# A change to a kernel

A Trainium2 kernel in raw Bass. Each change is traced through the code before it is run; then its result is given, and at the end why.

## The inputs

From the reference program:

~~~python
kernel_name = 'mk_decoder_postln_d2_seqx_r8_ce7ea5'
~~~

The reference program's inputs, by name, type and shape:

~~~text
x: float32 [4, 256, 256]
ctx_512: float32 [4, 256, 64]
L0_attn_Wqkv: float32 [768, 256]
L0_attn_bqkv: float32 [768]
L0_attn_Wout: float32 [256, 256]
L0_attn_bout: float32 [256]
L0_xattn_W_k: float32 [64, 64]
L0_xattn_b_k: float32 [64]
L0_xattn_ln_gamma: float32 [256]
L0_xattn_ln_beta: float32 [256]
L0_ffn_W_g: float32 [1024, 256]
L0_ffn_W_u: float32 [1024, 256]
L0_ffn_W_d: float32 [256, 1024]
L1_attn_wq: float32 [256, 2048]
L1_attn_bq: float32 [2048]
L1_attn_wkv: float32 [256, 1024]
L1_attn_bkv: float32 [1024]
L1_attn_wo: float32 [2048, 256]
L1_xattn_Wq: float32 [256, 256]
L1_xattn_Wkv_expand: float32 [512, 64]
L1_xattn_Wout: float32 [256, 256]
L1_ffn_gate_w: float32 [16, 256]
L1_ffn_expert_bias: float32 [16]
L1_ffn_w_gate: float32 [16, 128, 256]
L1_ffn_w_up: float32 [16, 128, 256]
L1_ffn_w_down: float32 [16, 256, 128]
L1_ffn_sw_gate: float32 [128, 256]
L1_ffn_sw_up: float32 [128, 256]
L1_ffn_sw_down: float32 [256, 128]
~~~

## The kernel

This version passes the check below. Parts that the changes do not touch are left out, as marked.

~~~python
from contextlib import ExitStack
import numpy as np
import concourse.bass as bass
from concourse import mybir
F32 = mybir.dt.float32
BF16 = mybir.dt.bfloat16
U32 = mybir.dt.uint32
ACT = mybir.ActivationFunctionType
ALU = mybir.AluOpType
AX = mybir.AxisListType
P = 128
B, S, D = 4, 256, 256
TILES = B * S // P
C = D // P
NH, HD = 16, 16
G, QPG, DW = 4, 4, 128
L = 64
FF = 1024
E, I, TOPK = 16, 128, 4
EPS_LN, EPS_X, EPS_F = 1e-5, 1e-6, 1e-8
NEG = -1e30
ROUND = 1.5 * 2.0 ** 23
AHEAD = 4
START = 1
UN = 12
UW = 12
N_P, N_PT = 4, 3
class Steps:
    def __init__(self, sem):
        self.sem = sem
    def done(self, u):
        return u + (1 + AHEAD)
    def free(self, u, ring):
        return u + (1 + AHEAD - ring)
class BankUses:
    def __init__(self):
        self.count = [START, START, START]
        self.turn = 0
        self.of = {}
    def take(self, key):
        n = self.turn
        self.of[key] = (n, self.count[n])
        self.count[n] += 1
        self.turn = (n + 1) % 3
        return self.of[key]
def build(nc, t, stop=6):
    ctx = ExitStack()
    with ctx:
        def sb(name, shape, dt=F32):
            return ctx.enter_context(nc.sbuf_tensor(name, shape, dt))
        def sem(name):
            return ctx.enter_context(nc.semaphore(name))
        X = sb("X", [P, TILES, D])
        XT = sb("XT", [P, C, B * S])
# ... lines 55 to 105 left out
        sg = sb("sg", [P, 2, 512])
        pr = sb("pr", [P, 2, 512])
        prT = sb("prT", [P, 4, 512])
        ww = sb("ww", [P, 2560])
        bw = sb("bw", [P, 8])
        bws = sb("bws", [P, 8])
        bvw = sb("bvw", [P, P])
        pes = sb("pes", [P, 2, S])
        peb = sb("peb", [P, 5, S])
        qw = sb("qw", [P, QPG, B * S])
        kw = sb("kw", [P, B * S])
        vw = sb("vw", [P, TILES, DW])
        aw = sb("aw", [P, 2, QPG, S])
        xq = sb("xq", [P, C, D])
        xkv = sb("xkv", [L, 2 * D])
        xo = sb("xo", [P, C, D])
        gw = sb("gw", [P, C, E])
        eb = sb("eb", [P, E])
        we = wqkv[:, :, :]
# ... lines 125 to 132 left out
        cws = sb("cws", [P, TILES, E])
        csum = sb("csum", [P, TILES])
        cinv = sb("cinv", [P, TILES])
        cw = sb("cw", [P, TILES, E])
        cwe = sb("cwe", [P, 2, TILES])
        raw = qw[:, :, :].rearrange("p (u c) n -> p u c n", u=2)
        hid = aw[:, :, :, :].rearrange("p a h n -> p (a h n)").rearrange("p (s n) -> p s n", s=4)
        def bank(name):
            return ctx.enter_context(nc.psum_tensor(name, [P, 512], F32))
        pS = [bank("pS0"), bank("pS1")]
        pT = bank("pT")
        pO = [bank("pO0"), bank("pO1")]
        pG = [bank("pG0"), bank("pG1"), bank("pG2")]
        ld = {k: sem("loaded_" + k) for k in ("x0", "x", "qkv", "a0", "x1", "ctx", "f", "w", "x2", "e",
                                              "wide", "wo", "exp0", "exp1")}
        consts = sem("consts")
        zeroed = sem("zeroed")
        gfull = [sem(f"general{n}_full") for n in range(3)]
        gread = [sem(f"general{n}_read") for n in range(3)]
        k_spread = [[sem(f"keys{j}{tl}_spread") for tl in range(C)] for j in range(2)]
        passed = {e: sem("passed_" + e) for e in ("dve", "pe", "sp")}
        score = Steps(sem("score_done"))
        maxed = Steps(sem("max_done"))
        exped = Steps(sem("exp_done"))
        recip = Steps(sem("recip_done"))
        normed = Steps(sem("norm_done"))
        transp = Steps(sem("transpose_done"))
        copied = Steps(sem("probT_done"))
# ... lines 161 to 173 left out
        e_step = sem("e_step")
        e_gu = Steps(sem("e_gate_up"))
        e_silu = Steps(sem("e_silu"))
        e_h = Steps(sem("e_hidden"))
        e_cw = sem("e_cw")
        stored = sem("stored")
        uses = BankUses()
        LOOP_USES = {3: (0, 16, G), 5: (2, 8, E // 2)}
        base = {}
        def loop_uses(sub, extra=0):
            first, per, count = LOOP_USES[sub]
            base[sub] = list(uses.count)
            for n in range(2):
                uses.count[n] += (first + per * count + extra) // 2
        def gk(sub, i, n):
            first, per, _ = LOOP_USES[sub]
            return i * (per // 2) + (base[sub][n % 2] + (first + n) // 2)
        def g_take(pe, k, n):
            pe.wait_ge(gread[n], k)
            return pG[n]
        def g_wait(eng, k, n):
            eng.wait_ge(gfull[n], k + 1)
            return pG[n]
        def g_result(eng, k, n):
            eng.wait_ge(gread[n], k + 1)
        def full(eng, *key):
            n, k = uses.of[key]
            return g_wait(eng, k, n), n
        def result(eng, *key):
            n, k = uses.of[key]
            g_result(eng, k, n)
        KINDS = (("first", 0), ("second", 0), ("second", 2))
        narrow_units = [(4 * hg + o, kind) for hg in range(4) for kind, o in KINDS]
        wide_units = [(o, kind) for b in range(B) for kind, o in KINDS]
        UNITS_AT = {0: 0, 3: B * UN, 4: B * UN + G * UW}
        OUTS_AT = {0: 0, 3: B * 2, 4: B * 2 + G * 8}
        def by_head(ap, kind):
            return ap.rearrange("p (h k) -> p h k", h=4 if kind == "first" else 2)
        FIRST_STEP = -13
        STEPS_END = {0: (B - 1) * UN + 53, 4: (B - 1) * UN + 22}
        LAST_AT = {0: 50, 4: 20}
        LAST_AT = {0: 50, 4: 20}
        LAST_AT = {0: 50, 4: 20}
        SPREADS = {0: 0, 4: B // 2}
        def tasks(sub, s):
            return [(b, s - UN * b) for b in range(B)]
        def unit(sub, s):
            if 0 <= s < B * UN:
                return s // UN, s % UN, UNITS_AT[sub] + s
            return None
        def f_unit(o, at):
            return (o - at) // 2 if 0 <= o - at < 8 and (o - at) % 2 == 0 else None
        LN_STEPS = [4, 3, 3, 3, 3, 3]
        block = ctx.enter_context(nc.Block())
        @block.tensor
        def _(pe):
# ... lines 230 to 233 left out
            def take(*key):
                n, k = uses.take(key)
                return g_take(pe, k, n), n
            def score_unit(sub, u0, u, b, h0, kind):
                pe.wait_ge(exped.sem, exped.free(u0 + u, 2))
                bank = pS[u % 2]
                v = by_head(bank[:, :], kind)
# ... lines 241 to 255 left out
            def transpose_unit(u0, u):
                pe.wait_ge(normed.sem, normed.done(u0 + u))
                pe.wait_ge(copied.sem, copied.free(u0 + u, 1))
                for q in range(4):
                    a = pe.transpose(pT[:, q * P:(q + 1) * P], prob[:, u % N_P, q * P:(q + 1) * P], ident[:, :])
                a.then_inc(transp.sem, 1)
# ... lines 262 to 278 left out
            def transpose_batch(src, *key):
                bank, n = take(*key)
                for c in range(C):
                    for q in range(2):
                        a = pe.transpose(bank[:, c * S + q * P:c * S + (q + 1) * P], src[:, q, c * P:(c + 1) * P], ident[:, :])
                a.then_inc(gfull[n], 1)
# ... lines 285 to 298 left out
            def project_values(sub, b):
                bank, n = take("v", sub, b)
                for q in range(2):
                    tok = b * S + q * P
                    if sub == 4:
                        a = pe.matmul(bank[:, q * D:(q + 1) * D], cx[:, tok:tok + P], xkv[:, D:2 * D], start=True, stop=True)
                    else:
                        for c in range(C):
                            a = pe.matmul(bank[:, q * D:(q + 1) * D], XT[:, c, tok:tok + P], wqkv[:, c, 2 * D:3 * D],
                                          start=c == 0, stop=c == 1)
                a.then_inc(gfull[n], 1)
            def out_projection(sub, b, wo):
                if sub == 0 and b == 0:
                    pe.wait_ge(ld["a0"], 64)
                pe.wait_ge(oread.sem, oread.done(OUTS_AT[sub] + 2 * b + 1))
                bank, n = take("out", sub, b)
                for q in range(2):
                    for c in range(C):
                        a = pe.matmul(bank[:, q * D:(q + 1) * D], an[:, b % 2, c, q * P:(q + 1) * P], wo[:, c, :],
                                      start=c == 0, stop=c == 1)
                a.then_inc(gfull[n], 1)
# ... lines 320 to 380 left out
            def stream(sub, wo):
                for s in range(FIRST_STEP, STEPS_END[sub]):
                    at = unit(sub, s)
                    if at is not None:
                        b, k, _ = at
                        if k == 0:
                            result(pe, "q", sub, b)
                            result(pe, "v", sub, b)
                        if k in (0, 6):
                            pe.wait_ge(k_spread[b % 2][k // 6], 8 * 16 * (SPREADS[sub] + b // 2 + 1))
                        score_unit(sub, UNITS_AT[sub], s, b, *narrow_units[k])
                    if unit(sub, s - 3) is not None:
                        transpose_unit(UNITS_AT[sub], s - 3)
                    at = unit(sub, s - 4)
                    if at is not None:
                        b, k, _ = at
                        value_unit(sub, UNITS_AT[sub], 2 * b + k // 6, OUTS_AT[sub], s - 4, k % 6 == 0, b, *narrow_units[k])
                    for b, o in tasks(sub, s):
                        if o == -11:
                            if sub == 0:
                                pe.wait_ge(ld["x" if b else "x0"], 16)
                            else:
                                pe.wait_ge(x_done[3], b + 1)
                            transpose_batch(X[:, 2 * b:2 * b + 2, :], "xT", sub, b)
                        if o == -10:
                            project(sub, b, "q")
                        if o == -9:
                            project(sub, b, "k")
                        if o == -8:
                            project_values(sub, b)
                        if o == 17:
                            out_projection(sub, b, wo)
                        if sub == 0 and stop > 1:
                            gated_softmax(b, o)
                        if sub == 0 and stop > 2:
                            feed_forward(b, o)
                        if o == LAST_AT[sub] and stop > (3 if sub == 0 else 5):
                            pe.wait_ge(x_done[2 if sub == 0 else 4], b + 1)
                            transpose_batch(X[:, 2 * b:2 * b + 2, :], "last", sub, b)
# ... lines 420 to 443 left out
            if stop > 3:
# ... lines 445 to 447 left out
                with pe.Fori(0, G) as g:
                    pe.wait_ge(ld["wide"], (g + 1) * 48)
                    for h in range(QPG + 1):
                        for half in range(2):
                            n = 2 * h + half
                            bank = g_take(pe, gk(3, g, n), n % 2)
                            for c in range(C):
                                w = ww[:, c * 512 + h * P:c * 512 + (h + 1) * P] if h < QPG else ww[:, 1024 + c * 256:1024 + c * 256 + P]
                                a = pe.matmul(bank[:, :], w, XT[:, c, half * 512:(half + 1) * 512], start=c == 0, stop=c == 1)
                            a.then_inc(gfull[n % 2], 1)
                    for half in range(2):
                        n = 10 + half
                        bank = g_take(pe, gk(3, g, n), n % 2)
                        for q in range(4):
                            for c in range(C):
                                a = pe.matmul(bank[:, q * P:(q + 1) * P], XT[:, c, (4 * half + q) * P:(4 * half + q + 1) * P],
                                              ww[:, 1024 + c * 256 + P:1024 + (c + 1) * 256], start=c == 0, stop=c == 1)
                        a.then_inc(gfull[n % 2], 1)
                    for n in (10, 11):
                        g_result(pe, gk(3, g, n), n % 2)
                    pe.wait_ge(ld["wo"], (g + 1) * 16)
                    wide_attention(g, ww[:, 1536:2560])
            if stop > 4:
                pe.wait_ge(ld["x2"], 48)
                stream(4, xo)
            if stop > 5:
                pe.wait_ge(ld["e"], 32)
                loop_uses(5, extra=4)
                for b in range(B):
                    result(pe, "last", 4, b)
                for n in (0, 1):
                    bank = g_take(pe, base[5][n], n)
                    for q in range(4):
                        for c in range(C):
                            tile = 4 * n + q
                            a = pe.matmul(bank[:, q * E:(q + 1) * E], XT[:, c, tile * P:(tile + 1) * P], gw[:, c, :],
                                          start=c == 0, stop=c == 1)
                    a.then_inc(gfull[n % 2], 1)
                def gate_up(v, q):
                    s, half = (q // 2) % 2, q % 2
                    pe.wait_ge(e_silu.sem, e_silu.free(v, 2))
                    pe.wait_ge(e_h.sem, e_h.free(v, 2))
                    for u, bank in ((0, pS[half]), (1, (pT, pG[2])[half])):
                        for c in range(C):
                            o = u * D + c * P
                            a = pe.matmul(bank[:, :], we[:, s, o:o + P], XT[:, c, half * 512:(half + 1) * 512], start=c == 0, stop=c == 1)
                    a.then_inc(e_gu.sem, 1)
                def down(i, v, q):
                    pe.wait_ge(e_h.sem, e_h.done(v))
                    for n in (2 * q, 2 * q + 1):
                        bank = g_take(pe, gk(5, i, n), n % 2)
                        for w in range(2):
                            o = (2 * (n % 2) + w) * P
                            a = pe.matmul(bank[:, w * D:(w + 1) * D], hid[:, q % 4, o:o + P], we[:, (q // 2) % 2, 2 * D:3 * D],
                                          start=True, stop=True)
                        a.then_inc(gfull[n % 2], 1)
                with pe.Fori(0, E // 2) as i:
                    for q in range(4 + 1):
                        if q < 4:
                            if q % 2 == 0:
                                pe.wait_ge(ld[f"exp{q // 2}"], (i + 1) * 16)
                            gate_up(i * 4 + q, q)
                        if q >= 1:
                            down(i, i * 4 + (q - 1), q - 1)
                pe.wait_ge(ld["exp0"], (E // 2 + 1) * 16)
                for q in range(2 + 1):
                    if q < 2:
                        gate_up(2 * E + q, q)
                    if q >= 1:
                        down(E // 2, 2 * E + q - 1, q - 1)
        @block.sync
        def _(sp):
            def load(dst, src, key):
                sp.dma_start(dst, src).then_inc(ld[key], 16)
            def spread_keys(sub, b):
                if sub == 4 or b >= 2:
                    last = UNITS_AT[4] + (b - 2) * UN + UN - 1 if sub == 4 and b >= 2 else (
                        B * UN - 1 if sub == 4 else (b - 2) * UN + UN - 1)
                    sp.wait_ge(score.sem, score.done(last))
                sp.wait_ge(zeroed, 2)
                result(sp, "k", sub, b)
                for tl in range(C):
                    for g in range(8):
                        sp.dma_start(kbd[16 * g:16 * g + 16, b % 2, tl, g, :],
                                     qk[16 * g:16 * g + 16, b % 2, 2 + tl, :]).then_inc(k_spread[b % 2][tl], 16)
            def load_group(g):
                load(ww[:, 0:1536], t["wwide"][g, :, 0:1536].rearrange("o p n -> p (o n)"), "wide")
                load(bw[:, :], t["bwide"][g, :, :].rearrange("o p n -> p (o n)"), "wide")
                load(bvw[:, :], t["bvwide"][g, :].rearrange("o n -> (o n)").partition_broadcast(P), "wide")
            def load_group_out(g):
                load(ww[:, 1536:2560], t["wwide"][g, :, 1536:2560].rearrange("o p n -> p (o n)"), "wo")
# ... lines 539 to 567 left out
            if stop > 3:
                with sp.Fori(1, G) as g:
                    sp.wait_ge(gfull[1], gk(3, g, 11) - 7)
                    sp.wait_ge(gread[1], gk(3, g, 11) - 7)
                    sp.sem_inc(passed["sp"], 1)
                    sp.wait_ge(w_bias, g * 2 + START)
                    load_group(bass.ds(g, 1))
                    sp.wait_ge(gfull[1], gk(3, g, 15) - 7)
                    load_group_out(bass.ds(g, 1))
            if stop > 5:
# ... lines 578 to 582 left out
            if stop > 5:
                with sp.Fori(1, E // 2) as i:
                    for s in range(2):
                        sp.wait_ge(gfull[1], gk(5, i, 4 * s + 3) - 3)
                        load(we[:, s, :], t["wexp"][bass.ds(i * 2 + s, 1), :, :].rearrange("o p n -> p (o n)"), f"exp{s}")
                sp.wait_ge(gfull[1], gk(5, E // 2, 3) - 3)
                load(we[:, 0, :], t["wexp"][E, :, :], "exp0")
            sp.wait_ge(x_done[stop - 1], B)
            sp.dma_start(t["out"].rearrange("(t p) d -> p t d", p=P), X[:, :, :]).then_inc(stored, 16)
            sp.wait_ge(stored, 16)
        @block.gpsimd
        def _(pool):
            pool.sem_inc(normed.sem, AHEAD)
            pool.memset(ident[:, :], 0.0).then_inc(consts, 1)
            pool.memset(tri[:, :, :], 0.0).then_inc(consts, 1)
            pool.memset(mhalf[:, :], -0.5).then_inc(consts, 1)
            pool.iota(iota[:, :], pattern=[[1, E]], base=0, channel_multiplier=0,
                      allow_small_or_imprecise_dtypes=True).then_inc(consts, 1)
            pool.wait_ge(consts, 2)
            pool.affine_select(out=ident[:, :], in_=ident[:, :], compare_op=ALU.not_equal, fill=1.0,
                               base=0, pattern=[[-1, P]], channel_multiplier=1).then_inc(consts, 1)
            pool.affine_select(out=tri[:, :, :], in_=tri[:, :, :], compare_op=ALU.is_ge, fill=NEG,
                               base=0, pattern=[[0, 4], [-1, P]], channel_multiplier=1).then_inc(consts, 1)
            pool.wait_ge(consts, 5)
            pool.tensor_copy(identb[:, :], ident[:, :]).then_inc(consts, 1)
            pool.memset(kbd[:, :, :, :, :], 0.0).then_inc(zeroed, 1)
            def norm(u0, u, kind):
                pool.wait_ge(recip.sem, recip.done(u0 + u))
                v = by_head(prob[:, u % N_P, :], kind)
                n = v.shape[1]
                pool.tensor_tensor(v, v, rinv[:, u % N_P, 0:n].unsqueeze(2).broadcast_to(list(v.shape)),
                                   ALU.mult).then_inc(normed.sem, 1)
            def ln_root(sub, b):
                pool.wait_ge(ln_step[sub], (b + 1) * LN_STEPS[sub])
                pool.tensor_tensor(rstd[:, b, :], veps[:, b, :], mhalf[:, 0:2], ALU.pow).then_inc(ln_rstd[sub], 1)
            def stream(sub):
                for s in range(FIRST_STEP, STEPS_END[sub]):
                    for b, o in tasks(sub, s):
                        if sub == 4 and o == -13:
                            ln_root(3, b)
                        if o == 18:
                            ln_root(sub, b)
                        if sub == 0 and stop > 1:
                            if o == 26:
                                pool.wait_ge(x1_step, 9 * b + 3)
                                pool.tensor_tensor(xrs[:, :], xve[:, :], mhalf[:, 0:2], ALU.pow).then_inc(x1_rstd, 1)
                            if o == 29:
                                ln_root(1, b)
                        if sub == 0 and stop > 2:
                            if o == 31:
                                pool.wait_ge(f_step, 11 * b + 3)
                                pool.tensor_tensor(frs[:, :], fve[:, :], mhalf[:, 0:2], ALU.pow).then_inc(f_rstd, 1)
                            if o == 48:
                                ln_root(2, b)
                    at = unit(sub, s - 1)
                    if at is not None:
                        norm(UNITS_AT[sub], s - 1, narrow_units[at[1]][1])
            stream(0)
            if stop > 3:
                with pool.Fori(0, G) as g:
                    for u in range(UW):
                        norm(g * UW + UNITS_AT[3], u, wide_units[u][1])
            if stop == 4:
                for b in range(B):
                    ln_root(3, b)
            if stop > 4:
                stream(4)
            if stop > 5:
                for b in range(B):
                    ln_root(5, b)
        @block.scalar
        def _(act):
            act.sem_inc(exped.sem, AHEAD)
            act.sem_inc(oread.sem, AHEAD)
            act.sem_inc(e_silu.sem, AHEAD)
            act.sem_inc(w_bias, START)
            def exp_unit(u0, u, kind):
                act.wait_ge(maxed.sem, maxed.done(u0 + u))
                act.wait_ge(transp.sem, transp.free(u0 + u, N_P))
                src, dst = by_head(pS[u % 2][:, :], kind), by_head(prob[:, u % N_P, :], kind)
                for h in range(src.shape[1]):
                    e = act.activation(dst[:, h, :], src[:, h, :], ACT.Exp, bias=nmax[:, u % N_P, h:h + 1],
                                       accum_out=rsum[:, u % N_P, h:h + 1])
                e.then_inc(exped.sem, 1)
            def evacuate_out(sub, s):
                at = unit(sub, s)
                if at is None or at[1] % 6 != 5:
                    return
                b, k, u = at
                act.wait_ge(pved.sem, pved.done(u))
                if b >= 2:
                    full(act, "out", sub, b - 2)
                elif sub == 4:
                    full(act, "out", 0, b + 2)
                act.activation(an[:, b % 2, k // 6, :], pO[k // 6][:, 0:S], ACT.Copy).then_inc(oread.sem, 1)
# ... lines 678 to 691 left out
            def key_tiles(sub, b):
                if sub == 4 or b >= 2:
                    for tl in range(C):
                        act.wait_ge(k_spread[b % 2][tl], 8 * 16 * (SPREADS[sub] + b // 2))
                bank, n = full(act, "k", sub, b)
                if sub == 0:
                    for m in range(2):
                        a = act.activation(qk[:, b % 2, 2 + m, :], bank[:, m * S:(m + 1) * S], ACT.Identity,
                                           bias=bqk[:, 2 + m:3 + m])
                else:
                    a = act.activation(qk[:, b % 2, 2:4, :], bank[:, :].rearrange("p (m s) -> p m s", m=2), ACT.Copy)
                a.then_inc(gread[n], 1)
# ... lines 704 to 739 left out
            def sign_weights(s):
                if s == 0:
                    act.wait_ge(ld["f"], 48)
                if s < 4:
                    act.activation(sgu[:, s // 2, s % 2, :], raw[:, s // 2, s % 2, :], ACT.Sign).then_inc(signs, 1)
                else:
                    part = slice(4 * (s - 4), 4 * (s - 3))
                    act.activation(wd[:, part, :], wd[:, part, :], ACT.Sign).then_inc(signs, 1)
            def stream(sub):
                for s in range(FIRST_STEP, STEPS_END[sub]):
                    for b, o in tasks(sub, s):
                        if o == -9:
                            query_tiles(sub, b)
                        if o == -8:
                            key_tiles(sub, b)
                        if sub == 0 and stop > 1:
                            gated_softmax(b, o)
                        if sub == 0 and stop > 2:
                            feed_forward(b, o)
                    if sub == 0 and stop > 2 and 12 <= s < 18:
                        sign_weights(s - 12)
                    at = unit(sub, s)
                    if at is not None:
                        exp_unit(UNITS_AT[sub], s, narrow_units[at[1]][1])
                    evacuate_out(sub, s - 5)
# ... lines 765 to 783 left out
            if stop > 3:
                act.wait_ge(ld["w"], 16)
                with act.Fori(0, G) as g:
                    act.wait_ge(ld["wide"], (g + 1) * 48)
                    act.wait_ge(gread[1], gk(3, g, 9) - 7)
                    act.wait_ge(gread[0], gk(3, g, 8) - 7)
                    act.activation(bws[:, :], bw[:, :], ACT.Copy, scale=DW ** -0.5).then_inc(w_bias, 1)
                    act.wait_ge(w_bias, g * 2 + (START + 1))
                    for h in range(QPG + 1):
# ... lines 793 to 798 left out
            if stop > 5:
                for n in (0, 1):
                    bank = g_wait(act, base[5][n], n)
                    act.activation(sc_[:, 4 * n:4 * (n + 1), :], bank[:, 0:4 * E].rearrange("p (t e) -> p t e", e=E),
                                   ACT.Sigmoid).then_inc(gread[n % 2], 1)
                def silu_unit(v, q):
                    act.wait_ge(e_gu.sem, e_gu.done(v))
                    act.wait_ge(e_h.sem, e_h.free(v, 2))
                    act.activation(sg[:, q % 2, :], pS[q % 2][:, :], ACT.Silu).then_inc(e_silu.sem, 1)
                with act.Fori(0, E // 2) as i:
                    for q in range(4):
                        silu_unit(i * 4 + q, q)
                for q in range(2):
                    silu_unit(2 * E + q, q)
        @block.vector
        def _(dve):
            for st in (maxed, recip, copied, e_h):
                dve.sem_inc(st.sem, AHEAD)
            for st in gread:
                dve.sem_inc(st, START)
            dve.memset(vn[:, :, :, :, :], 0.0).then_inc(zeroed, 1)
            def max_unit(u0, u, kind):
                dve.wait_ge(score.sem, score.done(u0 + u))
                v = by_head(pS[u % 2][:, :], kind)
                dve.reduce_max(nmax[:, u % N_P, 0:v.shape[1]], v, AX.X, negate=True).then_inc(maxed.sem, 1)
            def recip_unit(u0, u, kind):
                dve.wait_ge(exped.sem, exped.done(u0 + u))
                dve.wait_ge(normed.sem, normed.free(u0 + u, N_P))
                n = 4 if kind == "first" else 2
                dve.reciprocal(rinv[:, u % N_P, 0:n], rsum[:, u % N_P, 0:n]).then_inc(recip.sem, 1)
            def copy_unit(u0, u):
                dve.wait_ge(transp.sem, transp.done(u0 + u))
                dve.wait_ge(pved.sem, pved.free(u0 + u, N_PT))
                dve.tensor_copy(probT[:, u % N_PT, :], pT[:, :]).then_inc(copied.sem, 1)
            def ln_stats(sub, b):
                at = b * LN_STEPS[sub] + LN_STEPS[sub] - 3
                if sub > 0:
                    dve.wait_ge(x_done[sub - 1], b + 1)
                if at > 0:
                    dve.wait_ge(ln_step[sub], at)
                for q in range(2):
                    a = dve.bn_stats(stat[:, b, q, :], X[:, 2 * b + q, :])
                a.then_inc(ln_step[sub], 1)
                dve.wait_ge(ln_step[sub], at + 1)
                for q in range(2):
                    a = dve.bn_aggr(mv[:, b, q, :], stat[:, b, q, :])
                a.then_inc(ln_step[sub], 1)
                dve.wait_ge(ln_step[sub], at + 2)
                dve.tensor_scalar(veps[:, b, :], mv[:, b, :, 1], EPS_LN, None, ALU.add).then_inc(ln_step[sub], 1)
            def ln_apply(sub, b):
                dve.wait_ge(ln_rstd[sub], b + 1)
                for q in range(2):
                    a = dve.tensor_scalar(X[:, 2 * b + q, :], X[:, 2 * b + q, :], mv[:, b, q, 0:1], rstd[:, b, q:q + 1],
                                          ALU.subtract, ALU.mult)
                a.then_inc(x_done[sub], 1)
            def add_out(sub, b):
                if sub == 0 and b == 0:
                    dve.wait_ge(ld["a0"], 64)
                    dve.wait_ge(ld["x1"], 48)
                bank, n = full(dve, "out", sub, b)
                xb = X[:, 2 * b:2 * b + 2, :]
                dve.tensor_tensor(xb, bank[:, :].rearrange("p (t d) -> p t d", t=2), xb, ALU.add).then_inc(gread[n], 1)
                result(dve, "out", sub, b)
                if sub == 0:
                    dve.tensor_tensor(xb, xb, bout[:, :].unsqueeze(1).broadcast_to([P, 2, D]), ALU.add).then_inc(ln_step[0], 1)
                ln_stats(sub, b)
            def copy_xT(b, *key):
                bank, n = full(dve, *key)
                dve.tensor_copy(XT[:, :, b * S:(b + 1) * S], bank[:, :].rearrange("p (c s) -> p c s", c=C)).then_inc(gread[n], 1)
# ... lines 868 to 994 left out
            def stream(sub):
                for s in range(FIRST_STEP, STEPS_END[sub]):
                    for b, o in tasks(sub, s):
                        if sub == 4 and o == -13:
                            dve.wait_ge(gread[b % 2], gk(3, G - 1, 12 + b) + 1)
                            ln_stats(3, b)
                        if sub == 4 and o == -12:
                            ln_apply(3, b)
                        if o == -10:
                            copy_xT(b, "xT", sub, b)
                        if o == -7:
                            values(sub, b)
                        if o == 18:
                            add_out(sub, b)
                        if o == 19:
                            ln_apply(sub, b)
                        if sub == 0 and stop > 1:
                            gated_softmax(b, o)
                        if sub == 0 and stop > 2:
                            feed_forward(b, o)
                        if o == LAST_AT[sub] + 1 and stop > (3 if sub == 0 else 5):
                            copy_xT(b, "last", sub, b)
                    at = unit(sub, s)
                    if at is not None:
                        max_unit(UNITS_AT[sub], s, narrow_units[at[1]][1])
                    at = unit(sub, s - 1)
                    if at is not None:
                        recip_unit(UNITS_AT[sub], s - 1, narrow_units[at[1]][1])
                    if unit(sub, s - 3) is not None:
                        copy_unit(UNITS_AT[sub], s - 3)
# ... lines 1025 to 1076 left out
            if stop > 5:
# ... lines 1078 to 1089 left out
                a.then_inc(e_step, 1)
                dve.wait_ge(e_step, 3)
                dve.tensor_copy(topf[:, :, :], topi[:, :, :]).then_inc(e_step, 1)
                dve.wait_ge(e_step, 4)
                dve.wait_ge(consts, 4)
                for q in range(TOPK):
                    a = dve.tensor_tensor(eq[:, :, q, :], iota[:, :].unsqueeze(1).broadcast_to(wide),
                                          topf[:, :, q:q + 1].broadcast_to(wide), ALU.is_equal)
                a.then_inc(e_step, 1)
                dve.wait_ge(e_step, 5)
                dve.tensor_reduce(pick[:, :, :], eq[:, :, :, :].rearrange("p t k e -> p t e k"), AX.X, ALU.add).then_inc(e_step, 1)
                dve.wait_ge(e_step, 6)
                dve.tensor_tensor(cws[:, :, :], pick[:, :, :], sc_[:, :, :], ALU.mult).then_inc(e_step, 1)
                dve.wait_ge(e_step, 7)
                dve.tensor_reduce(csum[:, :], cws[:, :, :], AX.X, ALU.add).then_inc(e_step, 1)
                dve.wait_ge(e_step, 8)
                dve.reciprocal(cinv[:, :], csum[:, :]).then_inc(e_step, 1)
                dve.wait_ge(e_step, 9)
                dve.tensor_tensor(cw[:, :, :], cws[:, :, :], cinv[:, :].unsqueeze(2).broadcast_to(wide), ALU.mult).then_inc(e_step, 1)
                dve.wait_ge(e_step, 10)
                def hidden(v, q):
                    dve.wait_ge(e_silu.sem, e_silu.done(v))
                    dve.tensor_tensor(hid[:, q % 4, :], (pT, pG[2])[q % 2][:, :], sg[:, q % 2, :], ALU.mult).then_inc(e_h.sem, 1)
                def combine(i, q):
                    for n in (2 * q, 2 * q + 1):
                        k = gk(5, i, n)
                        bank = g_wait(dve, k, n % 2)
                        dve.wait_ge(gread[n % 2], k)
                        for w in range(2):
                            tile = 4 * (q % 2) + 2 * (n % 2) + w
                            a = dve.scalar_tensor_tensor(X[:, tile, :], bank[:, w * D:(w + 1) * D],
                                                         cwe[:, (q // 2) % 2, tile:tile + 1], X[:, tile, :],
                                                         ALU.mult, ALU.add)
                        a.then_inc(gread[n % 2], 1)
                with dve.Fori(0, E // 2) as i:
                    dve.wait_ge(gread[1], gk(5, i, 1))
                    for s in range(2):
                        a = dve.tensor_copy(cwe[:, s, :], cw[:, :, bass.ds(i * 2 + s, 1)].rearrange("p t o -> p (t o)"))
                    a.then_inc(e_cw, 1)
                    dve.wait_ge(e_cw, i + 1)
                    for q in range(4 + 1):
                        if q < 4:
                            hidden(i * 4 + q, q)
                        if q >= 1:
                            combine(i, q - 1)
                dve.wait_ge(gread[1], gk(5, E // 2, 1))
                dve.memset(cwe[:, 0, :], 1.0).then_inc(e_cw, 1)
                dve.wait_ge(e_cw, E // 2 + 1)
                for q in range(2 + 1):
                    if q < 2:
                        hidden(2 * E + q, q)
                    if q >= 1:
                        combine(E // 2, q - 1)
                for n in (2, 3):
                    g_result(dve, gk(5, E // 2, n), n % 2)
                for b in range(B):
                    ln_stats(5, b)
                for b in range(B):
                    ln_apply(5, b)
def position_table():
    pos = np.arange(S, dtype=np.float32)[:, None]
    i = np.arange(0, DW, 2, dtype=np.float32)
    ang = pos * np.exp(-(np.log(np.float32(10000.0)) * i / np.float32(DW))).astype(np.float32)
    pe = np.zeros((S, DW), np.float32)
    pe[:, 0::2] = np.sin(ang)
    pe[:, 1::2] = np.cos(ang)
    return np.ascontiguousarray(np.stack([pe.T * np.float32(DW ** -0.5), pe.T], axis=1))
# ... lines 1157 to 1162 left out
    def expert(wg, wu, wd):
        n = wg.shape[0]
        up = [w.reshape(n, I, C, P).transpose(0, 3, 2, 1).reshape(n, P, C * I) for w in (wg, wu)]
        return np.concatenate([*up, wd.transpose(0, 2, 1)], axis=2)
# ... lines 1167 to 1194 left out
def kernel(**inputs):
    from concourse import bacc
    from concourse.bass_utils import run_bass_kernel_spmd as run
    arrays = layouts({k: np.asarray(v) for k, v in inputs.items()})
    nc = bacc.Bacc("TRN2", target_bir_lowering=False, num_devices=1)
    t = {k: nc.dram_tensor(f"in_{k}", v.shape, mybir.dt.from_np(v.dtype), kind="ExternalInput").ap()
         for k, v in arrays.items()}
    t["out"] = nc.dram_tensor("out", (B * S, D), F32, kind="ExternalOutput").ap()
    build(nc, t)
    res = run(nc, [{f"in_{k}": v for k, v in arrays.items()}], core_ids=[0])
    return res.results[0]["out"].reshape(B, S, D)
~~~

## The check

Each version is built for the chip and then run in the instruction-level simulator with its race detector on. The run must end, and the outputs must be finite and agree with the reference within bounds. A version can fail by a data race, a semaphore race, a deadlock, NaN or inf, wrong values, a read of memory that it has not written, or a refusal by the build. The simulator fills memory that was never written with NaN and refuses most reads of bytes that still belong to an earlier tile.

## Change 1, to the kernel above

~~~diff
--- before.py
+++ after.py
@@ -3,6 +3,7 @@
 import concourse.bass as bass
 from concourse import mybir
 F32 = mybir.dt.float32
+F32R = mybir.dt.float32r
 BF16 = mybir.dt.bfloat16
 U32 = mybir.dt.uint32
 ACT = mybir.ActivationFunctionType
@@ -106,16 +107,9 @@
         sg = sb("sg", [P, 2, 512])
         pr = sb("pr", [P, 2, 512])
         prT = sb("prT", [P, 4, 512])
-        ww = sb("ww", [P, 2560])
         bw = sb("bw", [P, 8])
         bws = sb("bws", [P, 8])
         bvw = sb("bvw", [P, P])
-        pes = sb("pes", [P, 2, S])
-        peb = sb("peb", [P, 5, S])
-        qw = sb("qw", [P, QPG, B * S])
-        kw = sb("kw", [P, B * S])
-        vw = sb("vw", [P, TILES, DW])
-        aw = sb("aw", [P, 2, QPG, S])
         xq = sb("xq", [P, C, D])
         xkv = sb("xkv", [L, 2 * D])
         xo = sb("xo", [P, C, D])
@@ -133,10 +127,22 @@
         cws = sb("cws", [P, TILES, E])
         csum = sb("csum", [P, TILES])
         cinv = sb("cinv", [P, TILES])
-        cw = sb("cw", [P, TILES, E])
+        cw = sb("cw", [P, TILES, E + 1])
         cwe = sb("cwe", [P, 2, TILES])
+        with ExitStack() as early:
+            def sb_early(name, shape):
+                return early.enter_context(nc.sbuf_tensor(name, shape, F32))
+            ww = sb_early("ww", [P, 2560])
+            pes = sb_early("pes", [P, 2, S])
+            peb = sb_early("peb", [P, 5, S])
+            qw = sb_early("qw", [P, QPG, B * S])
+            kw = sb_early("kw", [P, B * S])
+            vw = sb_early("vw", [P, TILES, DW])
+            aw = sb_early("aw", [P, 2, QPG, S])
+        XTr = sb("XTr", [P, 2, C, B * S], F32R)
+        hid = sb("hid", [P, 4, 2, 512], F32R)
+        wr = sb("wr", [P, 2, 2, 3 * D], F32R)
         raw = qw[:, :, :].rearrange("p (u c) n -> p u c n", u=2)
-        hid = aw[:, :, :, :].rearrange("p a h n -> p (a h n)").rearrange("p (s n) -> p s n", s=4)
         def bank(name):
             return ctx.enter_context(nc.psum_tensor(name, [P, 512], F32))
         pS = [bank("pS0"), bank("pS1")]
@@ -150,7 +156,7 @@
         gfull = [sem(f"general{n}_full") for n in range(3)]
         gread = [sem(f"general{n}_read") for n in range(3)]
         k_spread = [[sem(f"keys{j}{tl}_spread") for tl in range(C)] for j in range(2)]
-        passed = {e: sem("passed_" + e) for e in ("dve", "pe", "sp")}
+        passed = {e: sem("passed_" + e) for e in ("dve", "pe", "pool", "sp")}
         score = Steps(sem("score_done"))
         maxed = Steps(sem("max_done"))
         exped = Steps(sem("exp_done"))
@@ -175,19 +181,26 @@
         e_gu = Steps(sem("e_gate_up"))
         e_silu = Steps(sem("e_silu"))
         e_h = Steps(sem("e_hidden"))
+        e_hi = Steps(sem("e_hidden_high"))
+        e_lo = Steps(sem("e_hidden_low"))
         e_cw = sem("e_cw")
+        xt_parts = sem("xt_parts")
+        gu_parts = sem("gate_up_parts")
+        down_parts = sem("down_parts")
         stored = sem("stored")
         uses = BankUses()
-        LOOP_USES = {3: (0, 16, G), 5: (2, 8, E // 2)}
+        LOOP_USES = {3: (0, 16, G), 5: (2, 4, E + 1)}
         base = {}
-        def loop_uses(sub, extra=0):
+        def loop_uses(sub):
             first, per, count = LOOP_USES[sub]
             base[sub] = list(uses.count)
             for n in range(2):
-                uses.count[n] += (first + per * count + extra) // 2
+                uses.count[n] += (first + per * count) // 2
         def gk(sub, i, n):
             first, per, _ = LOOP_USES[sub]
             return i * (per // 2) + (base[sub][n % 2] + (first + n) // 2)
+        def down_k(v):
+            return v + (base[5][1] + 1)
         def g_take(pe, k, n):
             pe.wait_ge(gread[n], k)
             return pG[n]
@@ -210,7 +223,11 @@
         def by_head(ap, kind):
             return ap.rearrange("p (h k) -> p h k", h=4 if kind == "first" else 2)
         FIRST_STEP = -13
-        STEPS_END = {0: (B - 1) * UN + 53, 4: (B - 1) * UN + 22}
+        STEPS_END = {0: (B - 1) * UN + 53, 4: (B - 1) * UN + 23}
+        LAST_AT = {0: 50, 4: 20}
+        LAST_AT = {0: 50, 4: 20}
+        LAST_AT = {0: 50, 4: 20}
+        LAST_AT = {0: 50, 4: 20}
         LAST_AT = {0: 50, 4: 20}
         LAST_AT = {0: 50, 4: 20}
         LAST_AT = {0: 50, 4: 20}
@@ -223,6 +240,7 @@
             return None
         def f_unit(o, at):
             return (o - at) // 2 if 0 <= o - at < 8 and (o - at) % 2 == 0 else None
+        PASSES = [(0, 0), (1, 0), (0, 1)]
         LN_STEPS = [4, 3, 3, 3, 3, 3]
         block = ctx.enter_context(nc.Block())
         @block.tensor
@@ -472,7 +490,7 @@
                 stream(4, xo)
             if stop > 5:
                 pe.wait_ge(ld["e"], 32)
-                loop_uses(5, extra=4)
+                loop_uses(5)
                 for b in range(B):
                     result(pe, "last", 4, b)
                 for n in (0, 1):
@@ -488,33 +506,37 @@
                     pe.wait_ge(e_silu.sem, e_silu.free(v, 2))
                     pe.wait_ge(e_h.sem, e_h.free(v, 2))
                     for u, bank in ((0, pS[half]), (1, (pT, pG[2])[half])):
-                        for c in range(C):
+                        for m, (pw, px) in enumerate(PASSES * C):
+                            c = m // 3
                             o = u * D + c * P
-                            a = pe.matmul(bank[:, :], we[:, s, o:o + P], XT[:, c, half * 512:(half + 1) * 512], start=c == 0, stop=c == 1)
+                            a = pe.matmul(bank[:, :], wr[:, s, pw, o:o + P], XTr[:, px, c, half * 512:(half + 1) * 512],
+                                          start=m == 0, stop=m == 3 * C - 1)
                     a.then_inc(e_gu.sem, 1)
-                def down(i, v, q):
-                    pe.wait_ge(e_h.sem, e_h.done(v))
-                    for n in (2 * q, 2 * q + 1):
-                        bank = g_take(pe, gk(5, i, n), n % 2)
+                def down(v, q):
+                    pe.wait_ge(e_lo.sem, e_lo.done(v))
+                    for n in range(2):
+                        bank = g_take(pe, down_k(v), n)
                         for w in range(2):
-                            o = (2 * (n % 2) + w) * P
-                            a = pe.matmul(bank[:, w * D:(w + 1) * D], hid[:, q % 4, o:o + P], we[:, (q // 2) % 2, 2 * D:3 * D],
-                                          start=True, stop=True)
-                        a.then_inc(gfull[n % 2], 1)
+                            o = (2 * n + w) * P
+                            for m, (ph, pw) in enumerate(PASSES):
+                                a = pe.matmul(bank[:, w * D:(w + 1) * D], hid[:, q % 4, ph, o:o + P],
+                                              wr[:, (q // 2) % 2, pw, 2 * D:3 * D], start=m == 0, stop=m == 2)
+                        a.then_inc(gfull[n], 1)
+                pe.wait_ge(xt_parts, 2 * B)
+                pe.wait_ge(gu_parts, 2)
+                gate_up(0, 0)
+                gate_up(1, 1)
                 with pe.Fori(0, E // 2) as i:
-                    for q in range(4 + 1):
-                        if q < 4:
-                            if q % 2 == 0:
-                                pe.wait_ge(ld[f"exp{q // 2}"], (i + 1) * 16)
-                            gate_up(i * 4 + q, q)
-                        if q >= 1:
-                            down(i, i * 4 + (q - 1), q - 1)
-                pe.wait_ge(ld["exp0"], (E // 2 + 1) * 16)
-                for q in range(2 + 1):
-                    if q < 2:
-                        gate_up(2 * E + q, q)
-                    if q >= 1:
-                        down(E // 2, 2 * E + q - 1, q - 1)
+                    for q in range(4):
+                        if q % 2 == 0:
+                            pe.wait_ge(gu_parts, i * 4 + (q + 4))
+                        gate_up(i * 4 + (q + 2), q + 2)
+                        if q % 2 == 0:
+                            pe.wait_ge(down_parts, i * 4 + (q + 2))
+                        down(i * 4 + q, q)
+                pe.wait_ge(down_parts, 2 * E + 2)
+                for q in range(2):
+                    down(2 * E + q, q)
         @block.sync
         def _(sp):
             def load(dst, src, key):
@@ -583,9 +605,12 @@
             if stop > 5:
                 with sp.Fori(1, E // 2) as i:
                     for s in range(2):
-                        sp.wait_ge(gfull[1], gk(5, i, 4 * s + 3) - 3)
+                        sp.wait_ge(gu_parts, i * 4 + (2 * s - 2))
+                        sp.wait_ge(down_parts, i * 4 + (2 * s - 2))
+                        sp.sem_inc(passed["sp"], 1)
                         load(we[:, s, :], t["wexp"][bass.ds(i * 2 + s, 1), :, :].rearrange("o p n -> p (o n)"), f"exp{s}")
-                sp.wait_ge(gfull[1], gk(5, E // 2, 3) - 3)
+                sp.wait_ge(gu_parts, 2 * E - 2)
+                sp.wait_ge(down_parts, 2 * E - 2)
                 load(we[:, 0, :], t["wexp"][E, :, :], "exp0")
             sp.wait_ge(x_done[stop - 1], B)
             sp.dma_start(t["out"].rearrange("(t p) d -> p t d", p=P), X[:, :, :]).then_inc(stored, 16)
@@ -622,6 +647,12 @@
                             ln_root(3, b)
                         if o == 18:
                             ln_root(sub, b)
+                        if sub == 4 and o == 22 and stop > 5:
+                            result(pool, "last", 4, b)
+                            high, low, x = (ap[:, :, b * S:(b + 1) * S] for ap in (XTr[:, 0], XTr[:, 1], XT))
+                            pool.tensor_copy(high, x).then_inc(xt_parts, 1)
+                            pool.wait_ge(xt_parts, 2 * b + 1)
+                            pool.tensor_tensor(low, x, high, ALU.subtract).then_inc(xt_parts, 1)
                         if sub == 0 and stop > 1:
                             if o == 26:
                                 pool.wait_ge(x1_step, 9 * b + 3)
@@ -648,6 +679,31 @@
             if stop > 4:
                 stream(4)
             if stop > 5:
+                def split(e, s, cols, sem_):
+                    k = 2 * e
+                    pool.sem_inc(passed["pool"], 1)
+                    pool.tensor_copy(wr[:, s, 0, cols], we[:, s, cols]).then_inc(sem_, 1)
+                    pool.wait_ge(sem_, k + 1)
+                    pool.tensor_tensor(wr[:, s, 1, cols], we[:, s, cols], wr[:, s, 0, cols], ALU.subtract).then_inc(sem_, 1)
+                GU, DOWN = slice(0, 2 * D), slice(2 * D, 3 * D)
+                for e in range(2):
+                    pool.wait_ge(ld[f"exp{e}"], 16)
+                    split(e, e, GU, gu_parts)
+                    split(e, e, DOWN, down_parts)
+                def split_gu(e, s):
+                    pool.wait_ge(ld[f"exp{s}"], e * 8 + (16 - 8 * s))
+                    pool.wait_ge(e_gu.sem, e_gu.done(e * 2 - 3))
+                    split(e, s, GU, gu_parts)
+                def split_down(e, s):
+                    pool.wait_ge(gfull[1], down_k(e * 2 - 3) + 1)
+                    split(e, s, DOWN, down_parts)
+                with pool.Fori(1, E // 2) as i:
+                    split_gu(i * 2, 0)
+                    split_down(i * 2, 0)
+                    split_gu(i * 2 + 1, 1)
+                    split_down(i * 2 + 1, 1)
+                split_gu(E, 0)
+                split_down(E, 0)
                 for b in range(B):
                     ln_root(5, b)
         @block.scalar
@@ -655,6 +711,7 @@
             act.sem_inc(exped.sem, AHEAD)
             act.sem_inc(oread.sem, AHEAD)
             act.sem_inc(e_silu.sem, AHEAD)
+            act.sem_inc(e_hi.sem, AHEAD)
             act.sem_inc(w_bias, START)
             def exp_unit(u0, u, kind):
                 act.wait_ge(maxed.sem, maxed.done(u0 + u))
@@ -801,18 +858,25 @@
                     bank = g_wait(act, base[5][n], n)
                     act.activation(sc_[:, 4 * n:4 * (n + 1), :], bank[:, 0:4 * E].rearrange("p (t e) -> p t e", e=E),
                                    ACT.Sigmoid).then_inc(gread[n % 2], 1)
-                def silu_unit(v, q):
+                def silu_half(v, q):
                     act.wait_ge(e_gu.sem, e_gu.done(v))
                     act.wait_ge(e_h.sem, e_h.free(v, 2))
                     act.activation(sg[:, q % 2, :], pS[q % 2][:, :], ACT.Silu).then_inc(e_silu.sem, 1)
+                def hidden_high(v, q):
+                    act.wait_ge(e_h.sem, e_h.done(v))
+                    act.wait_ge(gfull[1], down_k(v - 4) + 1)
+                    act.activation(hid[:, q % 4, 0, :], pr[:, q % 2, :], ACT.Copy).then_inc(e_hi.sem, 1)
+                silu_half(0, 0)
+                silu_half(1, 1)
+                hidden_high(0, 0)
                 with act.Fori(0, E // 2) as i:
                     for q in range(4):
-                        silu_unit(i * 4 + q, q)
-                for q in range(2):
-                    silu_unit(2 * E + q, q)
+                        silu_half(i * 4 + (q + 2), q + 2)
+                        hidden_high(i * 4 + (q + 1), q + 1)
+                hidden_high(2 * E + 1, 1)
         @block.vector
         def _(dve):
-            for st in (maxed, recip, copied, e_h):
+            for st in (maxed, recip, copied, e_h, e_lo):
                 dve.sem_inc(st.sem, AHEAD)
             for st in gread:
                 dve.sem_inc(st, START)
@@ -1105,43 +1169,51 @@
                 dve.wait_ge(e_step, 8)
                 dve.reciprocal(cinv[:, :], csum[:, :]).then_inc(e_step, 1)
                 dve.wait_ge(e_step, 9)
-                dve.tensor_tensor(cw[:, :, :], cws[:, :, :], cinv[:, :].unsqueeze(2).broadcast_to(wide), ALU.mult).then_inc(e_step, 1)
-                dve.wait_ge(e_step, 10)
+                dve.tensor_tensor(cw[:, :, 0:E], cws[:, :, :], cinv[:, :].unsqueeze(2).broadcast_to(wide), ALU.mult).then_inc(e_step, 1)
+                dve.memset(cw[:, :, E:E + 1], 1.0).then_inc(e_step, 1)
+                dve.wait_ge(e_step, 11)
                 def hidden(v, q):
                     dve.wait_ge(e_silu.sem, e_silu.done(v))
-                    dve.tensor_tensor(hid[:, q % 4, :], (pT, pG[2])[q % 2][:, :], sg[:, q % 2, :], ALU.mult).then_inc(e_h.sem, 1)
-                def combine(i, q):
-                    for n in (2 * q, 2 * q + 1):
-                        k = gk(5, i, n)
-                        bank = g_wait(dve, k, n % 2)
-                        dve.wait_ge(gread[n % 2], k)
+                    dve.wait_ge(e_hi.sem, e_hi.free(v, 2))
+                    dve.wait_ge(e_lo.sem, e_lo.free(v, 2))
+                    dve.tensor_tensor(pr[:, q % 2, :], (pT, pG[2])[q % 2][:, :], sg[:, q % 2, :], ALU.mult).then_inc(e_h.sem, 1)
+                def hidden_low(v, q):
+                    dve.wait_ge(e_h.sem, e_h.done(v))
+                    dve.wait_ge(e_hi.sem, e_hi.done(v))
+                    dve.tensor_tensor(hid[:, q % 4, 1, :], pr[:, q % 2, :], hid[:, q % 4, 0, :], ALU.subtract).then_inc(e_lo.sem, 1)
+                def combine(v, q):
+                    for n in range(2):
+                        bank = g_wait(dve, down_k(v), n)
+                        dve.wait_ge(gread[n], down_k(v))
                         for w in range(2):
-                            tile = 4 * (q % 2) + 2 * (n % 2) + w
+                            tile = 4 * (q % 2) + 2 * n + w
                             a = dve.scalar_tensor_tensor(X[:, tile, :], bank[:, w * D:(w + 1) * D],
                                                          cwe[:, (q // 2) % 2, tile:tile + 1], X[:, tile, :],
                                                          ALU.mult, ALU.add)
-                        a.then_inc(gread[n % 2], 1)
+                        a.then_inc(gread[n], 1)
+                def expert_weights(e, s):
+                    return dve.tensor_copy(cwe[:, s, :], cw[:, :, e].rearrange("p t o -> p (t o)"))
+                hidden(0, 0)
+                hidden(1, 1)
+                hidden_low(0, 0)
                 with dve.Fori(0, E // 2) as i:
-                    dve.wait_ge(gread[1], gk(5, i, 1))
+                    dve.wait_ge(gread[1], down_k(i * 4))
                     for s in range(2):
-                        a = dve.tensor_copy(cwe[:, s, :], cw[:, :, bass.ds(i * 2 + s, 1)].rearrange("p t o -> p (t o)"))
+                        a = expert_weights(bass.ds(i * 2 + s, 1), s)
                     a.then_inc(e_cw, 1)
                     dve.wait_ge(e_cw, i + 1)
-                    for q in range(4 + 1):
-                        if q < 4:
-                            hidden(i * 4 + q, q)
-                        if q >= 1:
-                            combine(i, q - 1)
-                dve.wait_ge(gread[1], gk(5, E // 2, 1))
-                dve.memset(cwe[:, 0, :], 1.0).then_inc(e_cw, 1)
+                    for q in range(4):
+                        hidden(i * 4 + (q + 2), q + 2)
+                        hidden_low(i * 4 + (q + 1), q + 1)
+                        combine(i * 4 + q, q)
+                hidden_low(2 * E + 1, 1)
+                dve.wait_ge(gread[1], down_k(2 * E))
+                expert_weights(slice(E, E + 1), 0).then_inc(e_cw, 1)
                 dve.wait_ge(e_cw, E // 2 + 1)
-                for q in range(2 + 1):
-                    if q < 2:
-                        hidden(2 * E + q, q)
-                    if q >= 1:
-                        combine(E // 2, q - 1)
-                for n in (2, 3):
-                    g_result(dve, gk(5, E // 2, n), n % 2)
+                for q in range(2):
+                    combine(2 * E + q, q)
+                for n in range(2):
+                    g_result(dve, down_k(2 * E + 1), n)
                 for b in range(B):
                     ln_stats(5, b)
                 for b in range(B):
~~~

### Trace

1. Diff, in order.
 - `F32R` is added. `ww, pes, peb, qw, kw, vw, aw` move into an `early` ExitStack that closes before `XTr`, `hid`, `wr` (all F32R) are allocated. `hid` stops being a view of `aw`.
 - `cw` gains a 17th column. New semaphores: `passed["pool"]`, `e_hi`, `e_lo`, `xt_parts`, `gu_parts`, `down_parts`.
 - `LOOP_USES[5]` becomes (2, 4, 17), and `down_k` is added. `STEPS_END[4]` grows by one; the `LAST_AT` lines are repeats.
 - PE: three-pass `gate_up` and `down`, re-pipelined. SP: expert loads wait on the splits. Pool: splits of XT and of the weights. ACT: `silu_half`, `hidden_high`. DVE: `hidden` into `pr`, `hidden_low`, `combine(v, q)`.

2. Space. Early bytes per partition: ww 10240, pes 2048, peb 5120, qw 16384, kw 4096, vw 4096, aw 8192, together 50176. Late bytes: XTr 16384, hid 16384, wr 12288, together 45056. The late set fits inside the freed region, and `cw` adds 8·4 = 32 bytes. The full total cannot be formed from printed lines; the growth is tiny. Six semaphores are added against the 256 on the core, of which some are reserved.

3. Does the overlay race? If addresses are reused in order, XTr lies on ww, pes and most of peb; hid on the peb tail and qw; wr on the qw tail, kw, vw and the front of aw. The early names serve the wide layer, with `raw` (qw) serving the feed-forward before it. The first late write is Pool's `tensor_copy(high, x)` at o = 22, b = 0 of stream 4, after `result(pool, "last", 4, b)`. That needs DVE's `copy_xT`, which needs PE's transpose, which waits `x_done[4]`. DVE and PE reach those lines after their wide-layer work. PE's attention for batch 0 also consumed ACT's later exps, so ACT had left the wide loop. The wide reads are therefore ordered before the write. The wide_attention body is partly left out; nothing printed in stream 4 names an early buffer.

4. XT split. `xt_parts` gets 2 per batch; the middle wait `2 * b + 1` is 1, 3, 5, 7, and PE waits 2·4 = 8. Batch 3 at o = 22 is s = 58, inside the new end 36 + 23 = 59. Could Pool's new wait stall the stream? At step 22 + 12b it has normed through unit 20 + 12b, while PE at step 20 + 12b needs only unit 17 + 12b. DVE's recip at step 20 needs norm 16. No cycle follows.

5. Operands. Pool touches only SBUF. `hidden` reads one PSUM and one SBUF input; ACT and DVE write hid in SBUF. All matmul pairs are F32R on both sides, with outputs of 512 or 2×256 fp32, one bank. The Trainium skill's PSUM page says `first_mm` clears bits over the whole bank: in `down`, w = 1 with `start` clears w = 0's bits, but the w = 0 group is already complete, so its data stay.

6. Weight splits. `split` leaves the semaphore at 2e + 2. PE at q = 0 waits 4i + 4 for expert 2i + 1; at q = 2 it waits 4i + 6 for expert 2i + 2. At i = 7, q = 2 that is 34 = 2·17, produced by `split_gu(E, 0)`. `down_parts` waits are 4i + 2, 4i + 4 and a final 34, all matching.
 Load counts: e = 2 gives 32, e = 3 gives 24 + 8 = 32, e = 16 gives 144 = 9·16, with exp0 loaded 1 + 7 + 1 times.
 SP's wait 4i + 2s − 2 equals 2(e − 2) + 2, so both splits of the old tenant have finished reading `we`. The final wait 30 belongs to expert 14. PE no longer reads `we`, so the dropped gfull waits are covered.

7. Reuse of wr. `split_gu(e)` waits for gate_up 2e − 3, the last of expert e − 2. `split_down(e)` waits for bank 1 of down 2e − 3, the second bank issued; the skill's TensorE page says matmuls complete in program order, so bank 0's are done too.

8. Bank counts. The total per bank is (2 + 4·17)//2 = 35: one router use and 34 downs. Question: `down_k` uses `base[5][1]` for both banks, so is `base[5][0]` equal to it? Loop 3 adds the same to both. The rest depends on the number of `take` calls modulo 3. Stream 4 shows xT, q, k, v, out and last for each batch, but gated_softmax, feed_forward and the bodies of project are left out. An inequality would break the kernel; no printed line shows one. This stays open.

9. Hidden pipeline, first trips. PE: gate 0, 1, then (gate 2, down 0), (gate 3, down 1), and so on. ACT: silu 0, 1, high 0, then (silu 2, high 1). DVE: hidden 0, 1, low 0, then (hidden 2, low 1, combine 0). Gate 2 needs silu 0 and hidden 0; silu 2 needs gate 2 and hidden 0; high 1 needs hidden 1; low 1 needs high 1; down 0 needs low 0; combine 0 needs down 0. All were issued earlier or on an unblocked queue.
 Middle trip, i = 1: gate 6 needs gu_parts 8, from `split_gu(3, 1)`, which sits after `split_down(2, 0)` and needs down 1. That precedes gate 6 on PE. No deadlock.
 Last: the loop reaches gate 33, silu 33, hidden 33, high 32, low 32, combine 31; the tails do high 33, low 33, down 32–33, combine 32–33.

10. Slot reuse. pr has two slots: `hidden(v)` waits high v − 2 and low v − 2. hid has four: `hidden_high(v)` waits down v − 4, and `hidden_low` follows through `e_hi.done(v)`. For v = 0 the target is base − 2, an old value already met. sg and pS: silu v waits hidden v − 2, and gate v waits both silu and hidden v − 2. X: `combine` waits for its predecessor through `gread[n] >= down_k(v)`.

11. Expert weights. e_step goes 10 then 11, and the wait is 11. cwe is rewritten after combine 4i − 1 by `down_k(i * 4)`; the shared expert takes column 16 set to 1.0, and its e_cw target 9 is reached. Every cw column is written before use.

12. Builder questions: `k = 2 * e` with a loop expression on the right, and `v - 4` passing through −3 before base is added. The final targets are sensible; the Trainium skill does not say whether either form is refused.

13. Values. The high and low parts keep high·high, low·high and high·low, dropping only low·low, so accuracy should remain near fp32. The router still uses fp32 XT and gw, so expert choice is unchanged.

14. Weighing. No certain fault follows from printed lines. The riskiest new access is Pool's XTr write over the freed wide buffers, closed by `result(pool, "last", 4, b)`. The residual doubts are the equal bank bases and builder handling of expressions and F32R. The forecast is a pass.

Verdict before the run: it passes the check (chance of passing: 77 in 100).

### Result

The version passed the check.

## Why change 1 passed

A near version read memory that it had not written, or went out of bounds:

~~~text
RuntimeError: Attempt to read data for sbuf tensor xq (id: 75) accessed memory that's potentially conflicting with
  - aw (line 115, 
~~~

From that version to this one:

~~~diff
--- before.py
+++ after.py
@@ -111,17 +111,4 @@
         bws = sb("bws", [P, 8])
         bvw = sb("bvw", [P, P])
-        with ExitStack() as early:
-            def sb_early(name, shape):
-                return early.enter_context(nc.sbuf_tensor(name, shape, F32))
-            ww = sb_early("ww", [P, 2560])
-            pes = sb_early("pes", [P, 2, S])
-            peb = sb_early("peb", [P, 5, S])
-            qw = sb_early("qw", [P, QPG, B * S])
-            kw = sb_early("kw", [P, B * S])
-            vw = sb_early("vw", [P, TILES, DW])
-            aw = sb_early("aw", [P, 2, QPG, S])
-        XTr = sb("XTr", [P, 2, C, B * S], F32R)
-        hid = sb("hid", [P, 4, 2, 512], F32R)
-        wr = sb("wr", [P, 2, 2, 3 * D], F32R)
         xq = sb("xq", [P, C, D])
         xkv = sb("xkv", [L, 2 * D])
@@ -143,4 +130,17 @@
         cw = sb("cw", [P, TILES, E + 1])
         cwe = sb("cwe", [P, 2, TILES])
+        with ExitStack() as early:
+            def sb_early(name, shape):
+                return early.enter_context(nc.sbuf_tensor(name, shape, F32))
+            ww = sb_early("ww", [P, 2560])
+            pes = sb_early("pes", [P, 2, S])
+            peb = sb_early("peb", [P, 5, S])
+            qw = sb_early("qw", [P, QPG, B * S])
+            kw = sb_early("kw", [P, B * S])
+            vw = sb_early("vw", [P, TILES, DW])
+            aw = sb_early("aw", [P, 2, QPG, S])
+        XTr = sb("XTr", [P, 2, C, B * S], F32R)
+        hid = sb("hid", [P, 4, 2, 512], F32R)
+        wr = sb("wr", [P, 2, 2, 3 * D], F32R)
         raw = qw[:, :, :].rearrange("p (u c) n -> p u c n", u=2)
         def bank(name):
@@ -157,5 +157,5 @@
         gread = [sem(f"general{n}_read") for n in range(3)]
         k_spread = [[sem(f"keys{j}{tl}_spread") for tl in range(C)] for j in range(2)]
-        passed = {e: sem("passed_" + e) for e in ("dve", "pe", "sp")}
+        passed = {e: sem("passed_" + e) for e in ("dve", "pe", "pool", "sp")}
         score = Steps(sem("score_done"))
         maxed = Steps(sem("max_done"))
@@ -224,5 +224,7 @@
             return ap.rearrange("p (h k) -> p h k", h=4 if kind == "first" else 2)
         FIRST_STEP = -13
-        STEPS_END = {0: (B - 1) * UN + 53, 4: (B - 1) * UN + 22}
+        STEPS_END = {0: (B - 1) * UN + 53, 4: (B - 1) * UN + 23}
+        LAST_AT = {0: 50, 4: 20}
+        LAST_AT = {0: 50, 4: 20}
         LAST_AT = {0: 50, 4: 20}
         LAST_AT = {0: 50, 4: 20}
@@ -680,4 +682,5 @@
                 def split(e, s, cols, sem_):
                     k = 2 * e
+                    pool.sem_inc(passed["pool"], 1)
                     pool.tensor_copy(wr[:, s, 0, cols], we[:, s, cols]).then_inc(sem_, 1)
                     pool.wait_ge(sem_, k + 1)
~~~

The easiest place to break is the reuse of the SBUF bytes freed when the `early` block closes. The early buffers add to 50176 bytes per partition, and the late ones, `XTr`, `hid` and `wr`, to 45056. In this version the block stands after `cwe`, so `xq` is already allocated, and no printed `sb` call follows `wr`. Only the three late buffers take over freed bytes. Their first write waits on `result(pool, "last", 4, b)`, which follows the wide layer.

The near version had the block before `xq`. After the late buffers, 5120 freed bytes were left. With in-order reuse, `xq` (2048 bytes) sits at 45056 to 47104, inside `aw`, which covers 41984 to 50176. The message names that pair, a read of `xq` and `aw`. Its load is left out; likely it comes before the wide layer's use of `aw`, whose attention lines are partly left out.

The deciding rule, that a read of bytes conflicting with another tensor is refused, comes from the message. That version also ended stream 4 at `+ 22`: batch 3's split at step 58 would be skipped, leaving `xt_parts` at 6 against PE's wait for 8 (not run).

On a chip. No chip run of this version is shown, and a pass in the simulator leaves that open.

The trace in hindsight. The forecast was right. Steps 2 and 3 decided it: they add up both sets, lay the late buffers over the early ones and find the wait that orders the first write. They do not say why `xq` and its neighbours stay clear of the freed bytes, which is what the near version got wrong. The pass settles, for the simulator, the doubts of steps 8, 12 and 14: `base[5][1]` served both banks, and the builder took the loop expressions and F32R. Steps 3 and 8 leaned on left-out lines and said so in part; step 6 counts exp0's first load from an unprinted line.

To carry over. When buffers are freed early so that later ones reuse their bytes, list every allocation after the block closes, since each may land there, and check that its first write follows the last use of the old buffer.
